# A change to a kernel

A Trainium2 kernel in raw Bass. Each change is traced through the code before it is run; then its result is given, and at the end why.

## The inputs

From the reference program:

~~~python
kernel_name = 'mk_flamingo_gated_d4_seqx_r4_c4c661'
~~~

The reference program's inputs, by name, type and shape:

~~~text
x: float32 [8, 112, 256]
ctx_1024: float32 [8, 375, 256]
fside_BxSxS2_0: float32 [8, 112, 375]
mask_BxSxS2_ik1: int32 [8, 112, 375]
g_xattn: float32 [4]
g_ffn: float32 [4]
L0_xattn_ln1_g: float32 [256]
L0_xattn_ln1_b: float32 [256]
L0_xattn_ln2_g: float32 [256]
L0_xattn_ln2_b: float32 [256]
L0_xattn_Wq: float32 [256, 1024]
L0_xattn_Wkv: float32 [256, 2048]
L0_xattn_Wo: float32 [1024, 256]
L0_ffn_U1: float32 [256, 64]
L0_ffn_V1: float32 [64, 1024]
L0_ffn_b1: float32 [1024]
L0_ffn_U2: float32 [1024, 64]
L0_ffn_V2: float32 [64, 256]
L0_ffn_b2: float32 [256]
L1_xattn_Wq: float32 [256, 256]
L1_xattn_Wkv: float32 [256, 512]
L1_ffn_W_r: float32 [256, 256]
L1_ffn_W_k: float32 [256, 256]
L1_ffn_W_v: float32 [256, 256]
L1_ffn_mu_r: float32 [256]
L1_ffn_mu_k: float32 [256]
L2_xattn_wq_k: float32 [256, 256]
L2_xattn_wq_b: float32 [256]
L2_xattn_wk_k: float32 [256, 256]
L2_xattn_wk_b: float32 [256]
L2_xattn_wv_k: float32 [256, 256]
L2_xattn_wv_b: float32 [256]
L2_xattn_wo_k: float32 [256, 256]
L2_xattn_wo_b: float32 [256]
L2_ffn_wg: float32 [8, 256]
L2_ffn_w1: float32 [8, 1024, 256]
L2_ffn_w3: float32 [8, 1024, 256]
L2_ffn_w2: float32 [8, 256, 1024]
L3_xattn_Wq: float32 [256, 256]
L3_xattn_bq: float32 [256]
L3_xattn_Wk: float32 [256, 256]
L3_xattn_bk: float32 [256]
L3_xattn_Wv: float32 [256, 256]
L3_xattn_bv: float32 [256]
L3_xattn_Wo: float32 [256, 256]
L3_xattn_bo: float32 [256]
L3_ffn_ln1_g: float32 [256]
L3_ffn_ln1_b: float32 [256]
L3_ffn_w1: float32 [1024, 256]
L3_ffn_b1: float32 [1024]
L3_ffn_ln2_g: float32 [1024]
L3_ffn_ln2_b: float32 [1024]
L3_ffn_w2: float32 [256, 1024]
L3_ffn_b2: float32 [256]
~~~

## The kernel

This version passes the check below. Parts that the changes do not touch are left out, as marked.

~~~python
from contextlib import ExitStack
import concourse.bass as bass
from concourse import mybir
ALU = mybir.AluOpType
ACT = mybir.ActivationFunctionType
AX = mybir.AxisListType.X
F32 = mybir.dt.float32
F32R = mybir.dt.float32r
BF16 = mybir.dt.bfloat16
I32 = mybir.dt.int32
P = 128
B = 8
T = 112
S2 = 375
D = 256
DC = D // P
R = B * T
CR = S2 // 3
# ... lines 19 to 21 left out
ARENA = 47000
# ... lines 23 to 26 left out
class Memory:
    def __init__(self, nc, ctx, st, phase, words=ARENA, side="left"):
        self.nc, self.ctx, self.phase, self.words = nc, ctx, phase, words
        self.arena = ctx.enter_context(nc.sbuf_tensor(f"{phase}_arena", [P, words], F32, side=side)) if words else None
        self.banks = st["banks"]
        self.at, self.bank = 0, 0
        self.used = st["semaphores"]
    def sb(self, name, shape, dt=F32):
        size = 1
        for n in shape[1:]:
            size *= n
        words = size if dt != BF16 else size // 2
        view = self.arena[0:shape[0], self.at:self.at + words]
        self.at += words + words % 2
        assert self.at <= self.words, (self.phase, name, self.at)
        if dt != F32:
            view = view.bitcast(dt)
        if len(shape) > 2:
            names = "abcd"[:len(shape) - 1]
            view = view.rearrange(f"p ({' '.join(names)}) -> p {' '.join(names)}",
                                  **dict(zip(names, shape[1:])))
        return view
    def rounded(self, name, shape):
        return self.ctx.enter_context(self.nc.sbuf_tensor(f"{self.phase}_{name}", shape, F32R))
    def ps(self, name, banks=1):
        first = self.bank
# ... lines 53 to 55 left out
    def sem(self, name):
        self.used.append(self.nc.alloc_semaphore(name=f"{self.phase}_{name}"))
        return self.used[-1]
def recycle_semaphores(nc, st, most=90):
# ... lines 60 to 74 left out
class Following:
    ROWS = B - 1
    def __init__(self, m, st, twice=False):
        st["turn"], st["ahead"], st["powered"] = 1 - st["turn"], self.ROWS, self.ROWS
        self.x, self.half, self.twice = st["x"], st["half"], twice
        self.stats, self.mv, self.ve, self.rstd = st["norms"][st["turn"]]
        self.stats_done, self.mv_done, self.ve_done = m.sem("f_stats_done"), m.sem("f_mv_done"), m.sem("f_ve_done")
# ... lines 82 to 94 left out
    def power(self, pool):
        rows = slice(0, self.ROWS)
        pool.wait_ge(self.ve_done, 1)
        pool.tensor_tensor(self.rstd[:, rows], self.ve[:, rows], self.half[:, rows], ALU.pow)
class Normalized:
    def __init__(self, m, st, out, banks, twice=False, affine=None, place=None):
        self.x, self.ident, self.out = st["x"], st["ident"], out
        self.twice, self.affine = twice, affine
        self.stats, self.mv, self.ve, self.rstd = st["norms"][st["turn"]]
        self.half, self.ahead, self.powered = st["half"], st["ahead"], st["powered"]
        self.xn = place if place is not None else m.sb("n_xn", [T, B, D])
        self.held = self.xn.shape[1]
        self.banks = [ps[:, 0:4 * T].rearrange("p (b t) -> p b t", b=4) for ps in banks]
        self.gb = m.sb("n_gb", [P, 2, DC]) if affine else None
        self.gb_loaded = m.sem("n_gb_loaded")
        self.stats_done, self.mv_done, self.ve_done = m.sem("n_stats_done"), m.sem("n_mv_done"), m.sem("n_ve_done")
        self.rstd_done, self.xn_done = m.sem("n_rstd_done"), m.sem("n_xn_done")
        self.turned, self.evacuated = m.sem("n_turned"), m.sem("n_evacuated")
# ... lines 113 to 162 left out
class Early:
    PAD = 378
    WORDS = 4096
    GROUPED = 4096 + 736
    def __init__(self, nc, ctx, name, io, wq, wk, wv, wo, qb, kb, vb, ob, group=None, mask=None):
        self.words = self.WORDS if group is None else self.GROUPED
        self.shared = ctx.enter_context(nc.sbuf_tensor(f"{name}_early", [P, self.words], F32))
        self.io, self.weights, self.biases = io, (("k", wk), ("q", wq), ("v", wv), ("o", wo)), (qb, kb, vb, ob)
        self.group, self.mask = group, mask
        self.loaded = nc.alloc_semaphore(name=f"{name}_early_loaded")
        self.all_loaded = 16 * (10 if group is None else 12)
    def places(self):
        arena, at = self.shared, 0
        def take(rows, words, dt=F32):
# ... lines 177 to 206 left out
def narrow_attention(nc, st, phase, early, gate=0, next_twice=False, spare=None):
    x, ident, tg, banks = st["x"], st["ident"], st["tanh_g"], st["banks"]
    headmask = st["headmask"]
    H, W, KEYS, PAD, NC = 16, 16, S2, 378, 3
    SZ, EVEN = PAD // NC, S2 + 1
    STEPS = 8
    PAIRS = STEPS * B
# ... lines 214 to 219 left out
    first = [("K", 0, 0), ("K", 1, 0), ("Q", 0, 0), ("Q", 1, 0), ("V", 0, 0), ("V", 1, 0)]
    first_bank = [7, 5, 6, 4, 7, 6]
# ... lines 222 to 232 left out
    place = {p: j for j, p in enumerate(ordered)}
# ... lines 234 to 236 left out
    with ExitStack() as ctx:
# ... lines 238 to 254 left out
        total, inv = m.sb("total", [T, 2, H]), m.sb("inv", [T, 2, H])
# ... lines 256 to 267 left out
        padded, cleared, evened, qmask_made = (m.sem(n) for n in (
            "padded", "cleared", "evened", "qmask_made"))
        w_high = {n: m.sem(f"w_{n}_high") for n in "kv"}
        w_low = {n: m.sem(f"w_{n}_low") for n in "kv"}
        ctx_high, ctx_low = m.sem("ctx_high"), m.sem("ctx_low")
        qb_scaled, qb_masked, wq_scaled, even_moved, odd_moved, q_high, q_low = (m.sem(n) for n in (
            "qb_scaled", "qb_masked", "wq_scaled", "even_moved", "odd_moved", "q_high", "q_low"))
        k_high, piece_ready, piece_moved, i_moved = (m.sem(n) for n in (
# ... lines 276 to 281 left out
        norm = Normalized(m, st, xs, [banks[:, j, :] for j in range(4)])
# ... lines 283 to 285 left out
        def _(sp):
# ... lines 287 to 293 left out
            def load_group(b):
                u = b % 2
                if b > 1:
                    sp.wait_ge(grouped_done, (b - 1) * PAIRS // B)
# ... lines 298 to 308 left out
        def low_queries(eng, b):
            high, rest = q_parts[b % 2]
            eng.wait_ge(q_high, b + 1)
            eng.tensor_tensor(rest[:], qm[:, :, :, b * T:(b + 1) * T], high[:].bitcast(F32), ALU.subtract).then_inc(q_low, 1)
        @block.gpsimd
        def _(pool):
            def low_context(b):
                u = b % 2
                pool.wait_ge(ctx_high, b)
                pool.tensor_tensor(kvT[u][1][:, :, 0:S2], raw[u], kvT[u][0][:, :, 0:S2].bitcast(F32),
                                   ALU.subtract).then_inc(ctx_low, 1)
# ... lines 320 to 334 left out
            def regroup(n):
                u = n // STEPS % 2
                for s in range(2):
                    pool.wait_ge(exp_done, 2 * n + s + 1)
# ... lines 339 to 357 stand in the diff
                b, k = n // STEPS, n % STEPS
                if grouped and n < PAIRS:
# ... lines 360 to 373 left out
        def _(pe):
            def piece(p, bank):
# ... lines 376 to 414 left out
            def bank_free(n):
                before = [later[j] for j in sorted(later) if j < n]
                if not before:
                    pe.wait_ge(piece_moved, moved(("V", 0, 0))[0])
                elif before[-1][0] == "I":
                    pe.wait_ge(i_moved, moved(before[-1])[1])
                elif before[-1][0] == "Q":
                    pe.wait_ge(even_moved, moved(before[-1])[2])
                    pe.wait_ge(odd_moved, moved(before[-1])[2])
                elif before[-1][0] == "M":
                    pe.wait_ge(spare.step, 1)
                else:
                    pe.wait_ge(piece_moved, moved(before[-1])[0])
            def scores(n):
                b, i, s = n // STEPS, n // 2 % 4, n % 2
                u, g, e = b % 2, i // 2, i % 2
                if n % STEPS == 0:
                    pe.wait_ge(piece_moved, moved(("K", 1, b))[0])
# ... lines 433 to 442 left out
            def turn(n):
                for s in range(2):
                    if grouped:
                        pe.wait_ge(grouped_done, n + 1)
                    else:
                        pe.wait_ge(exp_done, 2 * n + s + 1)
# ... lines 449 to 455 stand in the diff
                                          ident[0:T, 0:T])
                    mm.then_inc(t_ready, 1)
            def weigh(q):
                b, g, e = q // 4, q // 2 % 2, q % 2
                u = b % 2
                pe.wait_ge(copied0, 2 * q + 2)
                pe.wait_ge(copied1, 2 * q + 2)
                if q % 4 == 0:
                    pe.wait_ge(piece_moved, moved(("V", 1, b))[0])
                if e == 0:
                    if q == 0:
                        pe.wait_ge(piece_moved, moved(("V", 1, 0))[0])
                    else:
                        pe.wait_ge(o_moved, q // 2)
# ... lines 470 to 476 left out
            pe.wait_ge(early.loaded, early.all_loaded)
            pe.wait_ge(padded, 1)
            for j, p in enumerate(first):
                if p == ("Q", 0, 0):
                    norm.tensor(pe)
                    pe.wait_ge(wq_scaled, 1)
# ... lines 483 to 498 stand in the diff
                if n < PAIRS:
                    turn(n)
                if n >= 3 and n % 2 and n < PAIRS + 2:
                    weigh((n - 3) // 2)
                if n in later:
                    bank_free(n)
                    if later[n] == ("V", 0, 1):
                        pe.wait_ge(w_low["v"], 1)
                    piece(later[n], 7)
        @block.vector
        def _(dve):
            def evacuate(p, bank):
# ... lines 511 to 513 left out
                dve.wait_ge(piece_ready, place[p] + 1)
# ... lines 515 to 523 left out
                elif kind == "V":
                    for i, ch in enumerate(((0, 1), (2,))[arg]):
                        flat = v[u][:, ch, :, :].rearrange("k h w -> k (h w)")
# ... lines 527 to 531 left out
                elif kind == "Q":
                    dve.tensor_scalar(qm[:, arg, 0, b * HALF:(b + 1) * HALF], ps[:, 0:HALF], qbs[:, arg:arg + 1],
                                      qmask[:, 0:1], ALU.add, ALU.mult).then_inc(even_moved, 1)
# ... lines 535 to 540 left out
                op.then_inc(piece_moved, 1)
            def low_weights(n):
                dve.wait_ge(w_high[n], 1)
                dve.tensor_tensor(w_parts[n][1][:], w_raw[n], w_parts[n][0][:].bitcast(F32),
                                  ALU.subtract).then_inc(w_low[n], 1)
            def maximum(n):
                dve.wait_ge(s_ready, n + 1)
                j, r = 2 * (n % 2), n % 4
                if grouped:
                    b = n // STEPS
                    if n % STEPS == 0:
                        dve.wait_ge(neg_made, b + 1)
                    if n > 1:
                        dve.wait_ge(exp_done, 2 * (n - 1))
                    for s in range(2):
                        dve.memset(spacers[:, j + s:j + s + 1], 0.0)
                        dve.tensor_tensor_reduce(scored[j + s], banks[0:T, j + s, 0:KEYS], neg[b % 2], -1.0, LARGEST,
                                                 ALU.add, ALU.min, negmax[:, r, s:s + 1]).then_inc(max_ready, 1)
                else:
                    dve.tensor_reduce(negmax[:, r, :], banks[0:T, j:j + 2, 0:KEYS], AX, ALU.max,
                                      negate=True).then_inc(max_ready, 2)
# ... lines 562 to 567 left out
            def invert(gg):
# ... lines 569 to 572 left out
                dve.reciprocal(inv[:, u, 8 * g:8 * g + 8], total[:, u, 8 * g:8 * g + 8]).then_inc(inv_made, 1)
# ... lines 574 to 583 left out
            dve.wait_ge(early.loaded, early.all_loaded)
            dve.tensor_reduce(qmask, headmask[:].rearrange("p (a e) -> p e a", e=2), AX, ALU.add
                              ).then_inc(qmask_made, 1)
            dve.tensor_scalar(qbs, qbs, SCALE, None, ALU.mult).then_inc(qb_scaled, 1)
            dve.wait_ge(qb_scaled, 1)
            dve.wait_ge(qmask_made, 1)
# ... lines 590 to 606 stand in the diff
                if n == 1:
                    low_weights("v")
                if n >= 4 and n % 4 == 0 and n <= PAIRS:
                    invert(n // 4 - 1)
                if n >= 6 and n % 4 == 2 and n <= PAIRS + 2:
                    move_out(n // 4 - 1)
                if n - 1 in later and later[n - 1][0] != "I":
                    evacuate(later[n - 1], 7)
                    if later[n - 1][0] == "O":
                        dve.wait_ge(piece_moved, moved(later[n - 1])[0])
                        follow.row(dve, later[n - 1][2])
        @block.scalar
        def _(act):
            def high_context(b):
# ... lines 621 to 623 left out
                if b > 2:
                    act.wait_ge(piece_ready, place["V", 1, b - 2] + 1)
# ... lines 626 to 628 left out
            def exponent(n):
# ... lines 630 to 632 left out
                for s, (h, j) in enumerate(heads_of(n)):
# ... lines 634 to 637 left out
                    act.activation(prob[n % 4 * 2 + s][:, 0:KEYS], src, ACT.Exp, bias=negmax[:, n % 4, s:s + 1],
                                   scale=-1.0 if grouped else 1.0, accum_out=total[:, b % 2, h:h + 1]
# ... lines 640 to 646 left out
            def odd(p, bank):
                kind, arg, f = p
                act.wait_ge(piece_ready, place[p] + 1)
                act.wait_ge(even_moved, moved(p)[2])
                act.activation(qm[:, arg, 1, f * HALF:(f + 1) * HALF], banks[:, bank, 0:HALF], ACT.Identity,
                               bias=qbm[:, arg:arg + 1], scale=qmask[:, 1:2]).then_inc(odd_moved, 1)
            def high_queries(b):
                act.wait_ge(even_moved, 2 * (b // 4) + 2)
# ... lines 655 to 697 left out
def wide_attention(nc, st, phase, xT, io, wq, wk, wv, wo, latent_gb, ctx_gb, gate=0):
    x, ident, tg, headmask, banks = st["x"], st["ident"], st["tanh_g"], st["headmask"], st["banks"]
    H, KEYS, NC = 16, S2 + T, 4
    EVEN = KEYS + 1
    SZ = EVEN // NC
    INNER, MC, STEPS = wq.shape[1], 8, 8
    PAIRS = STEPS * B
    SCALE = 0.125
    AHEAD, KR, PR = 3, 4, 3
    ctx_rows = io["ctx"]
    first = [("C", 0, 0), ("C", 1, 0), ("K", 0, 0), ("Q", 0, 0), ("K", 1, 0), ("Q", 1, 0), ("K", 2, 0), ("Q", 2, 0),
# ... lines 709 to 724 left out
    place = {p: j for j, p in enumerate(ordered)}
    with ExitStack() as ctx:
# ... lines 727 to 740 left out
        rows = [m.sb(f"rows{u}", [CR, 3, D]) for u in range(2)]
# ... lines 742 to 746 left out
        negmax, total, inv = (m.sb(n, [T, 4, 2]) for n in ("negmax", "total", "inv"))
# ... lines 748 to 754 left out
        w_low = {n: m.sem(f"w_{n}_low") for n in "kqv"}
        rows_loaded = [m.sem(f"rows_loaded{u}") for u in range(2)]
        small_loaded, cleared, evened = m.sem("small_loaded"), m.sem("cleared"), m.sem("evened")
# ... lines 758 to 767 left out
        norm = Normalized(m, st, xT, [banks[:, j, :] for j in range(4)], True, latent_gb,
                          late_place[0:T, 0:B * D].rearrange("t (b d) -> t b d", b=B))
# ... lines 770 to 855 left out
        def _(pe):
            def piece(p):
                kind, arg, b = p
                z, j = kvT[b % 2], place[p]
                ps = banks[:, 6 + j % 2, :]
                if j > 1:
                    wait_moved(pe, ordered[j - 2])
                if kind == "C":
                    pe.wait_ge(cn_done, 3 * b + 3)
                    for r in range(3):
                        mm = pe.transpose(ps[:, CR * r:CR * r + CR], rows[b % 2][:, r, P * arg:P * arg + P],
                                          ident[0:CR, 0:CR])
                elif kind == "K":
                    if arg == 0:
                        pe.wait_ge(ctx_low, b + 1)
                        pe.wait_ge(lat_copied, 2 * b + 2)
                    for c in range(DC):
                        mm = split_product(pe, ps[:, 0:EVEN], [w[:, c, P * arg:P * arg + P] for w in w_parts["k"]],
                                           [y[:, c, :] for y in z], start=(c == 0), stop=(c == DC - 1))
                elif kind == "Q":
                    pe.wait_ge(x_low, DC * (b + 1))
                    for c in range(DC):
                        mm = split_product(pe, ps[:, 0:HALF], [w[:, c, P * arg:P * arg + P] for w in w_parts["q"]],
                                           [y[:, c, b * HALF:(b + 1) * HALF] for y in xs],
                                           start=(c == 0), stop=(c == DC - 1))
                elif kind == "V":
                    f, ch = arg // NC, arg % NC
                    for c in range(DC):
                        mm = split_product(pe, ps[0:SZ, :], [y[:, c, SZ * ch:SZ * ch + SZ] for y in z],
                                           [w[:, c, 512 * f:512 * f + 512] for w in w_parts["v"]],
                                           start=(c == 0), stop=(c == DC - 1))
                else:
                    pe.wait_ge(o_moved, 2 * b + 2)
                    for c in range(MC):
                        mm = pe.matmul(ps[0:T, 0:D], oT[b % 2][:, c, :], wos[:, c, :],
                                       start=(c == 0), stop=(c == MC - 1))
                mm.then_inc(piece_ready, 1)
# ... lines 893 to 961 left out
        def _(dve):
# ... lines 963 to 985 left out
            def low_weights(n, part=slice(None)):
                dve.wait_ge(w_high[n], 1)
                dve.tensor_tensor(w_parts[n][1][:, :, part], w_raw[n][:, :, part],
                                  w_parts[n][0][:, :, part].bitcast(F32), ALU.subtract).then_inc(w_low[n], 1)
# ... lines 990 to 1012 left out
            def maximum(n):
                dve.wait_ge(s_ready, n + 1)
                dve.tensor_reduce(negmax[:, n % 4, :], banks[0:T, 0:2, 0:KEYS], AX, ALU.max,
                                  negate=True).then_inc(max_ready, 1)
# ... lines 1017 to 1138 left out
def single_attention(nc, st, phase, io, gate=1):
    x, ident, tg, banks = st["x"], st["ident"], st["tanh_g"], st["banks"]
    NC = 3
    SCALE = 1.0 / 16
    ctxT, ctx_rows = io["ctxT"], io["ctx"]
    with ExitStack() as ctx:
# ... lines 1145 to 1150 left out
        rows = [m.sb(f"rows{b}", [CR, NC, D]) for b in range(B)]
# ... lines 1152 to 1154 left out
        negmax, total, inv, gain, warm = (m.sb(n, [T, B]) for n in ("negmax", "total", "inv", "gain", "warm"))
# ... lines 1156 to 1165 left out
        norm = Normalized(m, st, xs, [banks[:, j, :] for j in range(4)])
# ... lines 1167 to 1264 left out
        def _(dve):
            def maximum(b):
                dve.wait_ge(s_ready, b + 1)
                dve.tensor_reduce(negmax[:, b:b + 1], psS[b % 2][0:T, 0:S2], AX, ALU.max, negate=True
                                  ).then_inc(max_ready, 1)
# ... lines 1270 to 1342 left out
def low_rank_ffn(nc, st, xT, io, gate=4):
# ... lines 1344 to 1346 left out
    with ExitStack() as ctx:
# ... lines 1348 to 1360 left out
        psY = [psA[j // 2][:, j % 2, :] for j in range(4)]
        u1_loaded, v1_loaded, b1_loaded, loaded, biased = (m.sem(n) for n in (
# ... lines 1363 to 1366 left out
        norm = Normalized(m, st, xT, psY)
# ... lines 1368 to 1389 left out
        def _(pe):
# ... lines 1391 to 1406 left out
            for k in range(DC):
                rows = xT[:, k, :].rearrange("p (j f t) -> p f j t", f=2, t=T)
# ... lines 1409 to 1454 left out
def shift_ffn(nc, st, xT, io, early, gate=5):
    x, tg = st["x"], st["tanh_g"]
    with ExitStack() as ctx:
# ... lines 1458 to 1474 left out
        norm = Normalized(m, st, xT, psA)
# ... lines 1476 to 1570 left out
        def _(act):
            act.activation(warm, st["half"][:], ACT.Sigmoid)
            for n in range(2 * DC):
                k, c = n // 2, n % 2
                act.wait_ge(norm.turned, n + 1)
# ... lines 1576 to 1578 left out
                act.wait_ge(k_ready, n + 1)
                act.activation(relu[:, n, :], psA[n][:, 0:HALF], ACT.Relu).then_inc(relu_done, 1)
            for b in range(B):
# ... lines 1582 to 1589 stand in the diff
        self.E = E = wgT.shape[1]
        scratch = xT[:].rearrange("p c r -> p (c r)")
        self.at = 0
        def place(*shape):
            words = 1
            for n in shape:
                words *= n
            view = scratch[0:T, self.at:self.at + words]
            self.at += words
            names = "abcd"[:len(shape)]
# ... lines 1600 to 1611 stand in the diff
        self.e_at, self.t_at, self.b_at = m.sb("r_e_at", [T, E]), m.sb("r_t_at", [T, 1]), m.sb("r_b_at", [T, 2 * B])
# ... lines 1613 to 1620 stand in the diff
        self.row_b = m.sb("r_row_b", [T, size], BF16)
        self.part = [m.sb(f"r_part{j}", [T, 2 * B], BF16) for j in range(3)]
        self.remain = [m.sb(f"r_remain{j}", [T, 2 * B]) for j in range(2)]
        self.weights, self.slot_weight = m.sb("r_weights", [T, 2 * B, 3, late], BF16), m.sb("r_slot_weight", [P, late])
        self.slot_index = m.sb("r_slot_index", [T, 2 * B], I32)
        self.passed, self.expert_f = m.sb("r_passed", [1, blocks, E - 1]), m.sb("r_expert_f", [1, blocks])
        self.expert = m.sb("r_expert", [1, blocks], I32)
# ... lines 1628 to 1647 stand in the diff
            pool.iota(out, pattern, base=base, channel_multiplier=by_partition,
                      allow_small_or_imprecise_dtypes=True).then_inc(s, 1)
        numbers(self.rev, [[0, B], [-1, E]], base=E)
        numbers(self.before, [[1, E], [-1, E]])
        numbers(self.upper_f, [[1, T]], by_partition=-1)
        numbers(self.row_at, [[1, self.size]])
        numbers(self.starts, [[self.size, self.blocks + 2]])
        numbers(self.e_at, [[1, E]])
# ... lines 1656 to 1675 stand in the diff
        pe.wait_ge(self.s_sel_made, 1)
        flat = self.sel.rearrange("t b e -> t (b e)")
        pe.matmul(self.psC, self.upper, flat, start=True, stop=False)
# ... lines 1679 to 1683 left out
    def tensor_lists(self, pe):
        W = 2 * self.blocks
# ... lines 1686 to 1691 left out
    def tensor_weights(self, pe):
        pe.wait_ge(self.s_parts_made, 3)
        for n in range(2 * B):
            mm = pe.matmul(self.psW, self.hot[:, n, 0:P], self.weights[:, n].rearrange("t j h -> t (j h)"),
                           start=(n == 0), stop=(n == 2 * B - 1))
# ... lines 1697 to 1705 stand in the diff
        def stepped(op):
            op.then_inc(step, 1)
            count[0] += 1
        def settle():
            dve.wait_ge(step, count[0])
# ... lines 1711 to 1731 stand in the diff
            stepped(dve.tensor_reduce(self.first[:, k, :], w, AX, ALU.max))
            settle()
# ... lines 1734 to 1749 stand in the diff
                                  self.starts[:, 1:self.spans].unsqueeze(1).to_broadcast([T, E, self.spans - 1]), ALU.is_gt))
        settle()
        stepped(dve.tensor_reduce(self.more, self.over, AX, ALU.add))
        settle()
        stepped(dve.tensor_tensor(self.before_more, self.before, self.more.unsqueeze(1).to_broadcast([T, E, E]), ALU.mult))
# ... lines 1755 to 1782 left out
        settle()
        for n in range(2 * B):
            dve.tensor_scalar(self.hot[:, n, :], self.row_b, self.row[:, n:n + 1], None, ALU.is_equal
                              ).then_inc(self.s_hot_made, 1)
        dve.wait_ge(self.s_listed, 1)
# ... lines 1788 to 1793 stand in the diff
            stepped(dve.tensor_copy(self.part[j], whole))
            settle()
            if j < 2:
                stepped(dve.tensor_tensor(self.remain[j], whole, self.part[j], ALU.subtract))
# ... lines 1798 to 1805 left out
def sparse_ffn(nc, st, xT, io, early):
    x, ident = st["x"], st["ident"]
    E, _, I = io["L2_ffn_w1T"].shape
    IC = I // P
# ... lines 1810 to 1815 stand in the diff
    PART = SLAB // 2
    RING, DOWN = 12, 3
    rows_dram = nc.dram_tensor("f2_rows", (R, D), F32).ap()
    y_dram = nc.dram_tensor("f2_y", (BLOCKS * SIZE, D), F32).ap()
    with ExitStack() as ctx:
# ... lines 1821 to 1831 left out
        rows_place = m.sb("rows", [P, B * D])
        rows, ys = ([rows_place[:, (2 * n + j) * D:(2 * n + j + 1) * D] for j in range(2)] for n in range(2))
# ... lines 1834 to 1836 left out
        psX, psY = m.ps("psX"), m.ps("psY")
        spread = xT[:].rearrange("p c r -> p (c r)").rearrange("p (h r) -> p h r", h=LATE)
        back = ps1 + ps3
# ... lines 1840 to 1846 stand in the diff
        rows_loaded, y_stored = ([m.sem(f"{n}{j}") for j in range(2)] for n in ("rows_loaded", "y_stored"))
        got_loaded = [m.sem(f"got_loaded{b}") for b in range(B)]
# ... lines 1849 to 1866 left out
        def low_weights(eng, k, i, parts=1):
            high, rest = rounded_parts(k, i)
            whole = raw_part(k, i)
            eng.wait_ge(w_high, 4 * k + i + 1)
            c = whole.shape[1] // parts
            for j in range(parts):
                part = slice(j * c, (j + 1) * c)
                op = eng.tensor_tensor(rest[:, part, :], whole[:, part, :], high[:, part, :].bitcast(F32), ALU.subtract)
            op.then_inc(w_low_dve if k else w_low_pool, 1)
        @block.sync
        def _(sp):
# ... lines 1878 to 1890 left out
            def store(k):
                sp.wait_ge(y_moved, k + 1)
                sp.dma_start(y_dram[k * SIZE:(k + 1) * SIZE, :], ys[k % 2]).then_inc(y_stored[k % 2], 16)
# ... lines 1894 to 1921 left out
        def _(pool):
# ... lines 1923 to 1946 left out
            for j in range(2):
                pool.wait_ge(y_stored[j], 16 * ((BLOCKS - LATE + 1 - j) // 2))
# ... lines 1949 to 1954 left out
        def _(pe):
# ... lines 1956 to 1982 left out
            def down(k):
                pe.wait_ge(h_moved, 2 * k + 2)
                pe.wait_ge(down_loaded[k % DOWN], 16 * (k // DOWN + 1))
                if k > BLOCKS - LATE:
                    pe.wait_ge(late_moved, k - (BLOCKS - LATE))
                elif k:
                    pe.wait_ge(y_moved, k)
                else:
                    pe.wait_ge(routing.s_slot_weighted, 1)
                for c in range(IC):
                    mm = pe.matmul(psY[:, 0:D], hs[k % 2][:, c, :], down_w[k % DOWN][:, c, :],
                                   start=(c == 0), stop=(c == IC - 1))
                mm.then_inc(y_ready, 1)
# ... lines 1996 to 2001 stand in the diff
            turn(0)
            for k in range(BLOCKS):
# ... lines 2004 to 2014 left out
            pe.wait_ge(spread_made, LATE)
            pe.wait_ge(gated_done, 2 * BLOCKS)
# ... lines 2017 to 2079 left out
        def _(dve):
            def low_rows(k):
                dve.wait_ge(x_high, k + 1)
                high, rest = (z[:].rearrange("p c s -> p (c s)") for z in xs[k % 2])
                dve.tensor_tensor(rest, psX[:, 0:D], high.bitcast(F32), ALU.subtract).then_inc(x_low, 1)
            def gate(n):
# ... lines 2086 to 2089 left out
            def tokens():
                dve.wait_ge(placed, LATE)
                for h in range(LATE):
                    at = BLOCKS - LATE + h
                    dve.tensor_scalar(spread[:, h, :], spread[:, h, :], routing.token_f[:, 0, at:at + 1],
                                      routing.slot_weight[:, h:h + 1], ALU.is_equal, ALU.mult).then_inc(spread_made, 1)
            def move(k):
# ... lines 2097 to 2099 left out
                dve.tensor_copy(ys[k % 2], psY[:, 0:D]).then_inc(y_moved, 1)
            def gathered(b):
                dve.wait_ge(got_loaded[b], 32)
                for k in range(2):
                    if k:
                        dve.wait_ge(added, 2 * b + 1)
                    dve.scalar_tensor_tensor(x[:, b, :], got[:, k, b, :], routing.best[:, k, b:b + 1], x[:, b, :],
                                             ALU.mult, ALU.add).then_inc(added, 1)
# ... lines 2108 to 2116 left out
            for k in range(BLOCKS):
# ... lines 2118 to 2121 left out
                if more:
                    low_rows(k + 1)
                    low_weights(dve, k + 1, 0)
                    low_weights(dve, k + 1, 1)
                gate(2 * k + 1)
                if more:
                    low_weights(dve, k + 1, 2)
                    if k:
# ... lines 2130 to 2141 stand in the diff
ROUND = 1.5 * 2.0 ** 23
class QuantizedWeights:
    QUARTERS = 4
    def __init__(self, nc, ctx, st, io):
        self.io = io
        self.HID = HID = io["L3_ffn_w1T"].shape[1]
        self.HC = HID // P
        SLAB = DC * HID
        self.slab = SLAB
        m = Memory(nc, ctx, dict(st, semaphores=[]), "qw", words=3 * SLAB + 3 * HID + 3 * D + P + 44, side="right")
        self.w = [m.sb("w1", [P, SLAB]), m.sb("w2", [P, SLAB])]
        self.q = [m.sb("q1", [P, SLAB], BF16), m.sb("q2", [P, SLAB], BF16)]
        self.g1, self.c1, self.b2 = (m.sb(n, [T, D]) for n in ("g1", "c1", "b2"))
        self.b1, self.g2, self.c2 = (m.sb(n, [T, HID]) for n in ("b1", "g2", "c2"))
        self.ones, self.sums = m.sb("ones", [P, P]), m.sb("sums", [P, 2, 2])
        self.total, self.mean, self.scale = (m.sb(n, [P, 2]) for n in ("total", "mean", "scale"))
        self.gained, self.shift = m.sb("gained", [P, 1]), m.sb("shift", [P, 2])
        self.w_loaded, self.v_loaded, self.made, self.summed = (m.sem(n) for n in (
            "w_loaded", "v_loaded", "made", "summed"))
        self.totalled, self.step, self.scaled, self.quantized = (m.sem(n) for n in (
            "totalled", "step", "scaled", "quantized"))
# ... lines 2163 to 2180 left out
    def vector(self, dve, ps, tg):
        dve.tensor_reduce(self.total, ps[:, 0:4].rearrange("p (k h) -> p k h", h=2), AX, ALU.add).then_inc(self.step, 1)
        dve.wait_ge(self.step, 1)
        dve.tensor_scalar(self.mean, self.total, 1.0 / (D * self.HID), 1e-5, ALU.mult, ALU.max).then_inc(self.step, 1)
        dve.wait_ge(self.step, 2)
        dve.reciprocal(self.scale, self.mean).then_inc(self.scaled, 1)
        dve.tensor_scalar(self.gained, self.mean[:, 1:2], tg, None, ALU.mult).then_inc(self.step, 1)
# ... lines 2188 to 2191 left out
    def gpsimd(self, pool, j):
        op, piece = j % 3, j // 3
# ... lines 2194 to 2207 left out
    STEPS = 6 * QUARTERS
def quantized_ffn(nc, st, qw, out, gate=7):
    x, ident = st["x"], st["ident"]
# ... lines 2211 to 2213 left out
    with ExitStack() as ctx:
        m = Memory(nc, ctx, st, "f3", words=26000)
        norm = Normalized(m, st, None, [], twice=True)
# ... lines 2217 to 2228 left out
        psY = m.ps("psY")
# ... lines 2230 to 2319 left out
        def _(act):
# ... lines 2321 to 2329 left out
            def gelu(b):
# ... lines 2331 to 2333 left out
                act.activation(z[b % 3], psU[b % 2][0:T, :, :].rearrange("t f n -> t (f n)"), ACT.Gelu,
                               scale=back1[:, b:b + 1], accum_out=total[:, b:b + 1]).then_inc(gelu_done, 1)
# ... lines 2336 to 2372 left out
        def _(dve):
            def rows(b):
                hh, one = h[:, b, :], slice(b, b + 1)
# ... lines 2376 to 2402 left out
            def scaled(b):
                zz, one, done = z[b % 3], slice(b, b + 1), 4 * b
# ... lines 2405 to 2437 left out
def flamingo_program(nc, io, out, layers=range(8)):
    with ExitStack() as ctx:
        def sb(name, shape):
            return ctx.enter_context(nc.sbuf_tensor(name, shape, F32))
        st = dict(x=sb("x", [T, B, D]), ident=sb("ident", [P, P]), tanh_g=sb("tanh_g", [P, 8]),
                  headmask=sb("headmask", [P, 8]),
                  banks=ctx.enter_context(nc.psum_tensor("banks", [P, 8, 512], F32)),
# ... lines 2445 to 2447 left out
        xT = sb("xT", [P, DC, R])
# ... lines 2449 to 2505 left out
def kernel(**inputs):
# ... lines 2507 to 2512 left out
    io = {name: nc.dram_tensor(f"in_{name}", a.shape, _mybir.dt.from_np(a.dtype), kind="ExternalInput").ap()
# ... lines 2514 to 2518 left out
~~~

## The check

Each version is built for the chip and then run in the instruction-level simulator with its race detector on. The run must end, and the outputs must be finite and agree with the reference within bounds. A version can fail by a data race, a semaphore race, a deadlock, NaN or inf, wrong values, a read of memory that it has not written, or a refusal by the build. The simulator fills memory that was never written with NaN and refuses most reads of bytes that still belong to an earlier tile.

## Change 1, to the kernel above

~~~diff
--- before.py
+++ after.py
@@ -339,19 +339,22 @@
                     z = prob[n % 4 * 2 + s][:, 0:KEYS]
                     op = pool.tensor_tensor(z, z, gp[u], ALU.mult)
                 op.then_inc(grouped_done, 1)
+            def clear_spare(u):
+                flat = v[u].rearrange("k c h w -> k (c h w)").rearrange("k (g w) -> k g w", w=4 * W)
+                pool.memset(flat[:, :, W:3 * W], 0.0).then_inc(cleared, 1)
             pool.memset(zero, 0.0).then_inc(cleared, 1)
             norm.gpsimd_power(pool)
             pool.wait_ge(norm.xn_done, B)
             if spare is not None:
                 spare.gpsimd_ones(pool)
-            for z in v:
-                pool.memset(z, 0.0).then_inc(cleared, 1)
+            clear_spare(0)
             for z in prob:
                 pool.memset(z[:, KEYS:PAD], 0.0).then_inc(cleared, 1)
             pool.wait_ge(early.loaded, early.all_loaded)
             if grouped:
                 negate_mask(0)
             low_context(1)
+            clear_spare(1)
             pool.wait_ge(bias_scaled, 1)
             pool.tensor_tensor(x[:], x[:], obs.unsqueeze(1).to_broadcast([T, B, D]), ALU.add).then_inc(biased, 1)
             for n in range(PAIRS + 2):
@@ -449,7 +452,7 @@
                     if n:
                         pe.wait_ge((copied0, copied1)[s], n)
                     else:
-                        pe.wait_ge(piece_moved, 4)
+                        pe.wait_ge(piece_moved, 2)
                         pe.wait_ge(odd_moved, 2)
                     for c in range(NC):
                         mm = pe.transpose(psT[s][0:SZ, c * T:(c + 1) * T], prob[n % 4 * 2 + s][:, SZ * c:SZ * c + SZ],
@@ -483,16 +486,17 @@
                     pe.wait_ge(norm.evacuated, DC)
                 if p == ("V", 0, 0):
                     pe.wait_ge(piece_moved, 1)
-                if p == ("V", 1, 0):
-                    pe.wait_ge(even_moved, 1)
-                    pe.wait_ge(odd_moved, 1)
-                piece(p, first_bank[j])
-            pe.wait_ge(cleared, 11)
-            pe.wait_ge(evened, 4)
-            pe.wait_ge(w_low["k"], 1)
+                if p != ("V", 1, 0):
+                    piece(p, first_bank[j])
             norm.wait(pe)
             scores(0)
             scores(1)
+            pe.wait_ge(even_moved, 1)
+            pe.wait_ge(odd_moved, 1)
+            piece(first[5], first_bank[5])
+            pe.wait_ge(cleared, 12)
+            pe.wait_ge(evened, 4)
+            pe.wait_ge(w_low["k"], 1)
             for n in range(LAST):
                 if n + 2 < PAIRS:
                     scores(n + 2)
@@ -590,17 +594,18 @@
             dve.tensor_scalar(qbm, qbs, qmask[:, 1:2], None, ALU.mult).then_inc(qb_masked, 1)
             for j in range(2):
                 evacuate(first[j], first_bank[j])
-            if norm.powered:
-                low_weights("k")
             for j in range(2, 4):
                 evacuate(first[j], first_bank[j])
             low_queries(dve, 0)
-            dve.wait_ge(cleared, 3)
+            if norm.powered:
+                low_weights("k")
+            maximum(0)
+            dve.wait_ge(cleared, 11)
             evacuate(first[4], first_bank[4])
+            maximum(1)
             evacuate(first[5], first_bank[5])
-            maximum(0)
             for n in range(LAST + 1):
-                if n + 1 < PAIRS:
+                if 0 < n < PAIRS - 1:
                     maximum(n + 1)
                 if 0 < n <= PAIRS:
                     copy_turned(n - 1)
@@ -1582,8 +1587,9 @@
                 act.wait_ge(r_ready, b + 1)
                 act.activation(r[:, b, :], psR[b % 4][0:T, 0:D], ACT.Sigmoid).then_inc(r_done, 1)
 CAP = 30.0
+STRIP = 32
 class Assignment:
-    def __init__(self, m, st, xT, wgT, ps, size, blocks, late, gate=6):
+    def __init__(self, m, st, xT, wgT, ps, turned, size, blocks, late, gate=6):
         self.wgT, self.xT, self.st, self.gate = wgT, xT, st, gate
         self.size, self.blocks, self.late = size, blocks, late
         self.spans = (R + size - 1) // size
@@ -1600,12 +1606,12 @@
             if len(shape) > 1:
                 view = view.rearrange(f"t ({' '.join(names)}) -> t {' '.join(names)}", **dict(zip(names, shape)))
             return view
-        (self.capped, self.shifted, self.e, self.p, self.eq1, self.w1, self.p2, self.eq2, self.w2,
-         self.base) = (place(B, E) for n in range(10))
+        (self.eq1, self.w1, self.p2, self.eq2, self.w2, self.base) = (place(B, E) for n in range(6))
         self.over, self.before_more, self.picked = place(E, self.spans - 1), place(E, E), place(2, B, E)
         self.reached, self.inside = place(2 * B, blocks + 1), place(2 * B, blocks)
         assert self.at <= scratch.shape[1]
-        self.wg = m.sb("r_wg", [P, DC, E])
+        self.wg = m.sb("r_wg", [P, DC, STRIP])
+        self.strips = m.sb("r_strips", [P, R // 4])
         self.one = m.sb("r_one", [T, 2, B, E])
         self.rev, self.before = m.sb("r_rev", [T, B, E]), m.sb("r_before", [T, E, E])
         self.row_at, self.starts = m.sb("r_row_at", [T, size]), m.sb("r_starts", [T, blocks + 2])
@@ -1613,8 +1619,7 @@
         self.upper, self.ones = m.sb("r_upper", [T, T], BF16), m.sb("r_ones", [T, T], BF16)
         self.upper_f = m.sb("r_upper_f", [T, T])
         self.sel = m.sb("r_sel", [T, B + 1, E], BF16)
-        self.top, self.itop, self.max, self.sum, self.inv = (m.sb(f"r_{n}", [T, B]) for n in (
-            "top", "itop", "max", "sum", "inv"))
+        self.top, self.apart = m.sb("r_top", [T, B]), m.sb("r_apart", [T, B])
         self.best, self.first = m.sb("r_best", [T, 2, B]), m.sb("r_first", [T, 2, B])
         self.more, self.start, self.last = (m.sb(f"r_{n}", [T, E]) for n in ("more", "start", "last"))
         self.slot, self.block_of, self.row = (m.sb(f"r_{n}", [T, 2 * B]) for n in ("slot", "block_of", "row"))
@@ -1628,20 +1633,23 @@
         self.lists = m.sb("r_lists", [T, 2 * B, 2, blocks], BF16)
         self.token_f = m.sb("r_token_f", [P, size // P, blocks])
         self.token = m.sb("r_token", [P, size // P, blocks], I32)
-        self.psL = ps[0:T, 0:B * E].rearrange("p (b e) -> p b e", e=E)
+        self.psL = ps[:, 0:R // 4]
+        self.capped = turned[0:T, :, 0:2 * STRIP].rearrange("t q (h e) -> t q h e", h=2)[:, :, :, 0:E]
+        self.turned = turned
         self.psC = ps[0:T, B * E:2 * B * E + E]
         self.psT = ps[:, 256:256 + size // P * 2 * blocks]
         self.psW = ps[:, 384:384 + 3 * late]
-        (self.s_loaded, self.s_consts, self.s_l_ready, self.s_capped_done, self.s_shifted_done, self.s_e_done,
+        (self.s_loaded, self.s_consts, self.s_l_ready, self.s_capped_done, self.s_shifted_done, self.s_strips_done,
          self.s_step, self.s_sel_made, self.s_counted, self.s_expert_made, self.s_hot_made, self.s_listed,
          self.s_token_made, self.s_slot_made, self.s_weighted, self.s_parts_made, self.s_weights_listed,
          self.s_slot_weighted) = (m.sem(f"r_{n}") for n in (
-             "loaded", "consts", "l_ready", "capped_done", "shifted_done", "e_done", "step", "sel_made", "counted",
+             "loaded", "consts", "l_ready", "capped_done", "shifted_done", "strips_done", "step", "sel_made", "counted",
              "expert_made", "hot_made", "listed", "token_made", "slot_made", "weighted", "parts_made", "weights_listed",
              "slot_weighted"))
+        self.s_exp_done = m.sem("r_exp_done")
         self.hot = None
     def sync(self, sp):
-        sp.dma_start(self.wg[:], self.wgT.rearrange("(c p) e -> p c e", p=P)).then_inc(self.s_loaded, 16)
+        sp.dma_start(self.wg[:, :, 0:self.E], self.wgT.rearrange("(c p) e -> p c e", p=P)).then_inc(self.s_loaded, 16)
     def gpsimd(self, pool):
         E, s = self.E, self.s_consts
         def numbers(out, pattern, base=0, by_partition=0):
@@ -1656,20 +1664,30 @@
         numbers(self.t_at, [[0, 1]], base=1, by_partition=1)
         numbers(self.b_at, [[0, 2], [T, B]])
         pool.memset(self.ones, 1.0).then_inc(s, 1)
+        pool.memset(self.wg[:, :, E:STRIP], 0.0).then_inc(s, 1)
         pool.memset(self.sel[:, B, :], 0.0).then_inc(s, 1)
         pool.wait_ge(s, 3)
         pool.tensor_scalar(self.before, self.before, 0.5, None, ALU.is_ge).then_inc(s, 1)
         pool.tensor_scalar(self.upper, self.upper_f, 0.5, None, ALU.is_ge).then_inc(s, 1)
         pool.wait_ge(s, 4)
         pool.tensor_copy(self.row_b, self.row_at).then_inc(s, 1)
-    CONSTS = 13
+    CONSTS = 14
     def tensor_logits(self, pe):
         pe.wait_ge(self.s_loaded, 16)
-        for b in range(B):
-            for k in range(DC):
-                mm = pe.matmul(self.psL[:, b, :], self.xT[:, k, b * T:(b + 1) * T], self.wg[:, k, :],
-                               start=(k == 0), stop=(k == DC - 1))
+        pe.wait_ge(self.s_consts, self.CONSTS)
+        for k in range(DC):
+            for q in range(4):
+                mm = pe.matmul(self.psL[STRIP * q:STRIP * q + STRIP, :], self.wg[:, k, :],
+                               self.xT[:, k, R // 4 * q:R // 4 * (q + 1)], start=(k == 0), stop=(k == DC - 1))
         mm.then_inc(self.s_l_ready, 1)
+    def tensor_capped(self, pe):
+        pe.wait_ge(self.s_strips_done, 1)
+        for h in range(2):
+            for q in range(4):
+                rows = slice(STRIP * q, STRIP * q + STRIP)
+                mm = pe.transpose(self.turned[0:T, q, STRIP * h:STRIP * h + STRIP], self.strips[rows, h * T:h * T + T],
+                                  self.st["ident"][rows, rows])
+        mm.then_inc(self.s_capped_done, 1)
     def tensor_count(self, pe):
         E = self.E
         pe.wait_ge(self.s_consts, self.CONSTS)
@@ -1697,9 +1715,9 @@
         mm.then_inc(self.s_weights_listed, 1)
     def scalar(self, act):
         act.wait_ge(self.s_l_ready, 1)
-        act.activation(self.capped, self.psL, ACT.Tanh, scale=1.0 / CAP).then_inc(self.s_capped_done, 1)
+        act.activation(self.strips, self.psL, ACT.Tanh, scale=1.0 / CAP).then_inc(self.s_strips_done, 1)
         act.wait_ge(self.s_shifted_done, 1)
-        act.activation(self.e, self.shifted, ACT.Exp, scale=CAP).then_inc(self.s_e_done, 1)
+        act.activation(self.top, self.apart, ACT.Exp, scale=CAP).then_inc(self.s_exp_done, 1)
     def vector(self, dve):
         E, K, step = self.E, self.blocks, self.s_step
         count = [0]
@@ -1711,21 +1729,15 @@
         def wide(c):
             return c.unsqueeze(2).to_broadcast([T, B, E])
         dve.wait_ge(self.s_consts, self.CONSTS)
+        def pairs(c):
+            return c.rearrange("t (q h) e -> t q h e", h=2)
         dve.wait_ge(self.s_capped_done, 1)
-        stepped(dve.tensor_reduce(self.max, self.capped, AX, ALU.max))
-        settle()
-        dve.tensor_tensor(self.shifted, self.capped, wide(self.max), ALU.subtract).then_inc(self.s_shifted_done, 1)
-        dve.wait_ge(self.s_e_done, 1)
-        stepped(dve.tensor_reduce(self.sum, self.e, AX, ALU.add))
-        settle()
-        stepped(dve.reciprocal(self.inv, self.sum))
-        settle()
-        stepped(dve.tensor_tensor(self.p, self.e, wide(self.inv), ALU.mult))
-        for k, (p, eq, w) in enumerate(((self.p, self.eq1, self.w1), (self.p2, self.eq2, self.w2))):
+        for k, (p, eq, w) in enumerate(((self.capped, self.eq1, self.w1), (pairs(self.p2), self.eq2, self.w2))):
+            if k:
+                settle()
+            stepped(dve.tensor_reduce(self.best[:, k, :].rearrange("t (q h) -> t q h", h=2), p, AX, ALU.max))
             settle()
-            stepped(dve.tensor_reduce(self.best[:, k, :], p, AX, ALU.max))
-            settle()
-            stepped(dve.tensor_tensor(eq, p, wide(self.best[:, k, :]), ALU.is_equal))
+            stepped(dve.tensor_tensor(pairs(eq), p, pairs(wide(self.best[:, k, :])), ALU.is_equal))
             settle()
             stepped(dve.tensor_tensor(w, eq, self.rev, ALU.mult))
             settle()
@@ -1734,16 +1746,11 @@
             stepped(dve.tensor_tensor(self.one[:, k], w, wide(self.first[:, k, :]), ALU.is_equal))
             settle()
             if k == 0:
-                stepped(dve.scalar_tensor_tensor(self.p2, self.one[:, 0], -2.0, self.p, ALU.mult, ALU.add))
+                for h in range(2):
+                    stepped(dve.scalar_tensor_tensor(pairs(self.p2)[:, :, h], pairs(self.one[:, 0])[:, :, h], -4.0,
+                                                     p[:, :, h], ALU.mult, ALU.add))
         dve.tensor_tensor(self.sel[:, 0:B, :], self.one[:, 0], self.one[:, 1], ALU.add).then_inc(self.s_sel_made, 1)
-        stepped(dve.tensor_tensor(self.top, self.best[:, 0, :], self.best[:, 1, :], ALU.add))
-        settle()
-        stepped(dve.reciprocal(self.itop, self.top))
-        settle()
-        stepped(dve.tensor_tensor(self.best, self.best, self.itop.unsqueeze(1).to_broadcast([T, 2, B]), ALU.mult))
-        settle()
-        dve.tensor_scalar(self.best, self.best, self.st["tanh_g"][0:T, self.gate:self.gate + 1], None, ALU.mult
-                          ).then_inc(self.s_weighted, 1)
+        dve.tensor_tensor(self.apart, self.best[:, 1, :], self.best[:, 0, :], ALU.subtract).then_inc(self.s_shifted_done, 1)
         dve.wait_ge(self.s_counted, 1)
         total = self.psC[:, B * E:(B + 1) * E]
         stepped(dve.tensor_tensor(self.over, total.unsqueeze(2).to_broadcast([T, E, self.spans - 1]),
@@ -1788,6 +1795,15 @@
         stepped(dve.tensor_reduce(self.token_f, self.psT.rearrange("p (h s k) -> p h k s", s=2, k=K), AX, ALU.add))
         settle()
         dve.tensor_scalar(self.token, self.token_f, -1.0, 0.0, ALU.add, ALU.max).then_inc(self.s_token_made, 1)
+        dve.wait_ge(self.s_exp_done, 1)
+        stepped(dve.tensor_scalar(self.first[:, 0, :], self.top, 1.0, None, ALU.add))
+        settle()
+        stepped(dve.reciprocal(self.best[:, 0, :], self.first[:, 0, :]))
+        settle()
+        stepped(dve.tensor_tensor(self.best[:, 1, :], self.best[:, 0, :], self.top, ALU.mult))
+        settle()
+        dve.tensor_scalar(self.best, self.best, self.st["tanh_g"][0:T, self.gate:self.gate + 1], None, ALU.mult
+                          ).then_inc(self.s_weighted, 1)
         whole = self.best.rearrange("t k b -> t (k b)")
         dve.wait_ge(self.s_weighted, 1)
         for j in range(3):
@@ -1810,6 +1826,7 @@
     SIZE = P
     BLOCKS = (2 * R + E * SIZE - 1) // SIZE
     LATE = 2
+    AHEAD = 4
     HI = I // 2
     QC = HI // P
     SLAB = DC * I
@@ -1840,7 +1857,7 @@
         norm = Normalized(m, st, xT, ps1 + ps3, place=xn)
         follow = Following(m, st)
         st["powered"] = 0
-        routing = Assignment(m, st, xT, io["L2_ffn_wgT"], psY, SIZE, BLOCKS, LATE)
+        routing = Assignment(m, st, xT, io["L2_ffn_wgT"], psY, st["banks"][:, 0:4, :], SIZE, BLOCKS, LATE)
         routing.hot = gel_place[0:T, :].bitcast(BF16)[:, 0:2 * B * SIZE].rearrange("t (n s) -> t n s", n=2 * B)
         raw_loaded = [m.sem(f"raw_loaded{j}") for j in range(RING)]
         w_high, w_low_pool, w_low_dve = m.sem("w_high"), m.sem("w_low_pool"), m.sem("w_low_dve")
@@ -1996,6 +2013,7 @@
             norm.tensor(pe)
             norm.wait(pe)
             routing.tensor_logits(pe)
+            routing.tensor_capped(pe)
             routing.tensor_count(pe)
             routing.tensor_lists(pe)
             routing.tensor_weights(pe)
@@ -2130,12 +2148,12 @@
                         move(k - 1)
                     low_weights(dve, k + 1, 3)
             dve.wait_ge(routing.s_weighted, 1)
-            gathered(0)
-            gathered(1)
+            for b in range(AHEAD):
+                gathered(b)
             for b in range(B):
-                if b + 2 < B:
-                    gathered(b + 2)
                 returned(b)
+                if b + AHEAD < B:
+                    gathered(b + AHEAD)
                 if b:
                     dve.wait_ge(finished, b)
                     follow.row(dve, b - 1)
~~~

### Trace

1. The hunks, in the diff's order.
   - Narrow attention, Pool: the whole-tile memsets of `v` become `clear_spare(0)` before the `prob` pads and `clear_spare(1)` after `low_context(1)`. Semaphore `cleared`.
   - Narrow PE, `turn`: the `piece_moved` wait goes from 4 to 2.
   - Narrow PE prologue: V(1,0) into bank 6 moves behind `scores(0)` and `scores(1)`. The `cleared` wait goes from 11 to 12, and the `evened` and `w_low["k"]` waits move later.
   - Narrow DVE: `low_weights("k")` moves later, `maximum(0)` and `maximum(1)` move around the first V evacuations, and the `cleared` wait goes from 3 to 11.
   - `Assignment`: logits are computed as four 32-row strips in `psY`, transposed into banks 0-3. The softmax is replaced by an exp of a difference. `wg` is padded, `CONSTS` becomes 14, and `s_strips_done` and `s_exp_done` are new.
   - `sparse_ffn`: passes the banks, calls `tensor_capped`, and gathers with `AHEAD = 4`.

2. Coverage of `clear_spare`. The flattened tile is cut into groups of 4W = 64 words, and words 16 to 47 are zeroed. That fits a pair of heads with values at 0:16 and 48:64. The lines that write the values (527 to 531) and the shape of `v` are left out. No fault is shown.

3. `turn(0)` with `piece_moved` at 2. The first banks are 7, 5, 6, 4, 7, 6 for K0, K1, Q0, Q1, V0, V1. If `psT` uses banks 4 and 5, the earlier owners are K1 (`piece_moved` 2) and Q1 (`odd_moved` 2). Both are waited for. `weigh(0)` still waits for V(1,0) to be moved, and `bank_free` for V(0,0). The declaration of `psT` is left out, and nothing printed contradicts this.

4. DVE order. The order is now K0, K1, Q0, Q1, `low_queries(0)`, `low_weights("k")`, `maximum(0)`, wait on `cleared`, V0, `maximum(1)`, V1. PE issues K0, K1, Q0, Q1, V0, `scores(0)`, `scores(1)`, V1. Does `maximum(0)` wait for something behind it? It needs `s_ready` 1, whose PE instruction now stands before V1, so it does not. V1 waits for `even_moved` 1 and `odd_moved` 1, which free bank 6. The loop guard `0 < n < PAIRS - 1` gives `maximum(2)` to `maximum(127)`, so with the two in front each pair is covered once.

5. Count of `cleared`, before the change. Pool increments once for `zero`, once for each tile of `v`, and once for each tile of `prob`. `v` is indexed by `u = b % 2`, giving two. `prob` is indexed by `n % 4 * 2 + s`, which runs 0 to 7, giving eight. The values are `zero` 1, `v` 2 and 3, `prob` 4 to 11. The old waits were 3 on DVE and 11 on PE. They match the end of the `v` clears and the end of the `prob` clears exactly.

6. Count of `cleared`, after the change. `zero` gives 1, `clear_spare(0)` gives 2, the eight pads give 3 to 10, and `clear_spare(1)` gives 11. Each `clear_spare` holds one memset and one `.then_inc(cleared, 1)`. The total is still 11. DVE waits for 11, so it waits for both V tiles and is met. It depends on `low_context(1)`, hence on `ctx_high` 1 from ScalarE. ScalarE's order is left out, but nothing printed makes that step need a later DVE step.

7. PE now has `pe.wait_ge(cleared, 12)`. Could a left-out line supply a twelfth increment? One ahead of `zero` would have made the old PE wait of 11 stop one short, before the last `prob` pad. PE reads that pad through `prob[7]` at `turn(3)`, since the transpose takes `SZ * c` up to 378 columns, past `KEYS`. One from another engine, not ordered with Pool's, would have made the old counts 3 and 11 ambiguous. The passing code's two exact matches speak against both. The diff adds no increment, because it only splits two memsets from one loop into two calls. The twelfth increment therefore does not arrive.

8. Consequence. PE stops after V(1,0) and before `for n in range(LAST)`. It never issues `scores(2)` or `turn(0)`. DVE at n = 1 runs `maximum(2)`, which waits for `s_ready` 3, and stops too. ScalarE then waits for a transpose, and Pool for an exponential. The stop holds on every schedule.

9. Routing constants. The numbers are `rev`, `before`, `upper_f`, `row_at`, `starts`, `e_at`, `t_at`, `b_at` (8), then `ones`, the `wg` pad, the `sel` pad, `before`, `upper`, `row_b`, giving 14. `CONSTS` agrees. The pad and the DMA touch disjoint columns of `wg`, and PE waits for both.

10. Strips. Output q lies in partitions 32q to 32q+31 of one bank, 224 columns. The four groups are open together, with `start` at k = 0 for each. The Trainium skill's PSUM page says that groups in different quadrants of one bank are independent on trn2, so no group clears another's bits. `psL` overlaps `psC` in columns, but PE waits for `s_strips_done` first, which closes it.

11. Transposes. Row tile q writes bank q only, so the Trainium skill's rule against different row tiles in one bank (PSUM page) is kept. Column 224q + 112h + t is batch 2q + h, which agrees with `(q h)`. Rows E to 31 are zero logits, so they are finite. Later writers of banks 0-3 come after `tensor_count` has waited for `s_sel_made`, which follows the settled reads of `capped`. Each new DVE operation has at most one PSUM input.

12. Weights. The top two of tanh give the same choice as softmax, and -4 drops the first below any value in (-1, 1). Then 1/(1+e) and e/(1+e), with e = exp(30·difference), are the normalized pair. The rewrite of `best` follows `s_exp_done`, which follows the read for `apart`. This closes.

13. `AHEAD = 4`. Trips are `gathered` 0 to 3, then `returned(0)`, `gathered(4)`, up to `returned(3)`, `gathered(7)`. The `added` waits stay in order b = 0 to 7, and `got_loaded` is one semaphore per b. The body of `returned` is left out, and no cycle shows.

14. Weighing. The routing rewrite and the gather order show no fault. The one fault is the PE wait for 12 on a semaphore whose printed increments end at 11, met in the first narrow attention phase on every schedule. The remaining doubt is an unseen increment, which the old counts make unlikely. The forecast is a deadlock.

Verdict before the run: it deadlocks (chance of passing: 10 in 100).

### Result

The version deadlocked.

~~~text
DeadlockException: Deadlock detected!
simulate(): machine quiescent with 23 timeline(s) still parked — deadlock:
  core 0 I-6220: parked on SemWait { wait: SyncWait { sync_type: semaphore, id: 153, ant_name: Some("a2_grouped_done"), wait_mode: sem_ge_imm, wait_value: Some(8), wait_reg: None }, receive_overhead_ns: 0 }
  core 0 I-6286: parked on SemWait { wait: SyncWait { sync_type: semaphore, id: 152, ant_name: Some("a2_exp_done"), wait_mode: sem_ge_imm, wait_value: Some(5), wait_reg: None }, receive_overhead_ns: 35 }
  core 0 I-6685: parked on SemWait { wait: SyncWait { sync_type: semaphore, id: 130, ant_name: Some("a2_cleared"), wait_mode: sem_ge_imm, wait_value: Some(12), wait_reg: None }, receive_overhead_ns: 12 }
[cut]
~~~

## Trying a fix

Steps 6 and 7 found this fault: `a2_cleared` is parked at 12 while the printed increments end at 11. The Pool wait `a2_exp_done` at 5 is `regroup(2)`, so `maximum(1)` ran, and DVE had passed its own `cleared` wait of 11. The repair returns PE's count to 11; the message is cut after three waits.

~~~diff
--- before.py
+++ after.py
@@ -495,5 +495,5 @@
             pe.wait_ge(odd_moved, 1)
             piece(first[5], first_bank[5])
-            pe.wait_ge(cleared, 12)
+            pe.wait_ge(cleared, 11)
             pe.wait_ge(evened, 4)
             pe.wait_ge(w_low["k"], 1)
~~~

One `zero` clear, two `clear_spare` calls and eight `prob` pads give 11, so PE passes with every clear complete and issues `scores(2)` and `turn(0)`. DVE already waits for the same count. No instruction or space is added. The risk is what the stop hid: unwritten rows of `v` beyond the keys, which the narrower clears may leave, and the new routing, which has not run yet. These look sound but rest partly on left-out lines. Chance of passing: 77 in 100.

The patched version passed the check.

The run confirms that 11 is reachable and that the clears and the new routing satisfy the check; the patched version was not run on a chip. The patch cures the fault and takes nothing printed from the change. The order could be narrower: `turn(0)` reads only `prob[0]` and `prob[1]`, whose pads are cleared by count 4, and the last pad, count 10, is first read at `turn(3)`. On PE, 11 is wanted only before `v[1]` is read, and DVE's V0 evacuation needs at most 2. "The Pool wait" is likely, since no engine is named.

## Why change 1 failed

A wait for at least a count ends only if increments reach that count. That rule comes from the code's own arithmetic, and the Trainium skill's page on hangs lists unsatisfiable semaphore waits as a cause, so a chip would hang too. Before the change, PE's number equalled the total that Pool supplies. Splitting the memsets of `v` moved their increments and left that total alone, so the PE line needed no new number.

The trace in hindsight. The forecast was right, and by the real cause. Steps 6 and 7 decided it.

Step 4 is false in "`maximum(2)` to `maximum(127)`". `PAIRS` is 8 · 8 = 64 and the guard admits n = 1 to 62, so the loop gives `maximum(2)` to `maximum(63)`. Its claim that each pair is covered once still holds.

Step 7 had to argue against an increment in left-out lines, and the parked wait settles that. Step 6 left the path through `ctx_high` open; the patched version's pass shows that it completes. Steps 2, 3 and 13 rested partly on left-out lines, and that pass bore out their findings of no fault under this check. No second fault showed.

To carry over. When a change splits or moves clears that share one counting semaphore, list every increment in issue order and check that each wait's number is reached and is no lower than the count at the clear its reader needs.
